# Expert phase of the ViT tower: hidden layer computed already transposed, with static weight slots chosen by branches, and the block pipeline shortened by one stage

A Trainium2 kernel in raw Bass, reviewed for correctness before it was run.

## The reference

~~~python
import numpy as np
import jax
import jax.numpy as jnp
def _softmax(x, axis=-1):
    return jax.nn.softmax(x, axis=axis)
def _gelu(x):
    return jax.nn.gelu(x, approximate=True)
def _silu(x):
    return jax.nn.silu(x)
def _sigmoid(x):
    return jax.nn.sigmoid(x)
def _layernorm(x, axis=-1, eps=1e-05):
    m = jnp.mean(x, axis=axis, keepdims=True)
    v = jnp.var(x, axis=axis, keepdims=True)
    return (x - m) / jnp.sqrt(v + eps)
def _scatter_add(tgt, idx, src, axis=0):
    return tgt.at[idx].add(src)
def _segment_sum(src, seg, n):
    return jax.ops.segment_sum(src, seg, n)
kernel_name = 'mk_vit_tower_d1_tok_img768_r4_f1c994'
def setup_inputs(seed: int=0):
    np.random.seed(seed)
    _w = jnp.asarray
    def _rec_inputs():
        import jax
        import jax.numpy as jnp
        _rk = jax.random.key(seed)
        x = -0.00016672 + 0.999947 * jax.random.normal(jax.random.fold_in(_rk, 1), (64, 3, 96, 96), jnp.float32)
        return x
    x = _rec_inputs()
    def _L0_tok_setup():
        import jax, jax.numpy as jnp
        import numpy as np
        IMG = 96
        PATCH = 16
        C = 3
        PROJ = 192
        NUM_PATCHES = (IMG // PATCH) ** 2
        FLAT = C * PATCH * PATCH
        BATCH = 64
        def _patchify(x):
            B, c, H, Wd = x.shape
            hp, wp = (H // PATCH, Wd // PATCH)
            x = x.reshape(B, c, hp, PATCH, wp, PATCH)
            x = x.transpose(0, 2, 4, 1, 3, 5)
            return x.reshape(B, hp * wp, c * PATCH * PATCH)
        key = jax.random.key(seed)
        k1, k2, k3, k4 = jax.random.split(key, 4)
        x = jax.random.normal(k1, (BATCH, C, IMG, IMG), dtype=jnp.float32)
        bound = 1.0 / np.sqrt(FLAT)
        W = jax.random.uniform(k2, (PROJ, FLAT), minval=-bound, maxval=bound, dtype=jnp.float32)
        b = jax.random.uniform(k3, (PROJ,), minval=-bound, maxval=bound, dtype=jnp.float32)
        pos_emb = jax.random.normal(k4, (NUM_PATCHES, PROJ), dtype=jnp.float32)
        return {'x': x, 'W': W, 'b': b, 'pos_emb': pos_emb}
    _L0_tok_all = _L0_tok_setup()
    _L0_tok_in = {k: v for k, v in _L0_tok_all.items() if k in ('W', 'b', 'pos_emb')}
    del _L0_tok_all
    def _L0_attn_setup():
        import jax, jax.numpy as jnp
        import numpy as np
        from jax import lax
        B_SZ, L, D, N, R = (1, 1024, 192, 16, 48)
        def _soft_clamp(x, lo=0.0001, hi=10.0):
            center = (hi + lo) / 2.0
            half_range = (hi - lo) / 2.0
            return center + half_range * jnp.tanh((x - center) / half_range)
        key = jax.random.key(seed)
        ks = jax.random.split(key, 6)
        x = jax.random.normal(ks[0], (B_SZ, L, D), jnp.float32)
        A_log = jnp.log(jnp.broadcast_to(jnp.arange(1, N + 1, dtype=jnp.float32), (D, N)))
        D_param = jnp.ones((D,), jnp.float32)
        W_bc = jax.random.normal(ks[1], (D, 2 * N), jnp.float32) / np.sqrt(D).astype(np.float32)
        W_dt = jax.random.normal(ks[2], (D, R), jnp.float32) / np.sqrt(D).astype(np.float32)
        W_dtp = jax.random.normal(ks[3], (R, D), jnp.float32) / np.sqrt(R).astype(np.float32)
        dt = jax.random.uniform(ks[4], (D,), jnp.float32, 0.001, 0.1)
        dt = jnp.clip(dt, 0.0001)
        b_dt = dt + jnp.log(-jnp.expm1(-dt))
        rms_scale = jnp.ones((D,), jnp.float32)
        return {'x': x, 'A_log': A_log, 'D_param': D_param, 'W_bc': W_bc, 'W_dt': W_dt, 'W_dtp': W_dtp, 'b_dt': b_dt, 'rms_scale': rms_scale}
    _L0_attn_all = _L0_attn_setup()
    _L0_attn_in = {k: v for k, v in _L0_attn_all.items() if k in ('A_log', 'D_param', 'W_bc', 'W_dt', 'W_dtp', 'b_dt', 'rms_scale')}
    del _L0_attn_all
    def _L0_ffn_setup():
        import jax, jax.numpy as jnp
        import numpy as np
        G, E = (4, 8)
        KG, KE = (2, 2)
        D, M = (192, 768)
        SCALE = 0.02
        def _combine_weights(xf, Wg, bg, Wge, bge):
            N = xf.shape[0]
            glog = xf @ Wg + bg
            gtop, gidx = jax.lax.top_k(glog, KG)
            ggate = jax.nn.softmax(gtop, axis=-1)
            elog_all = jnp.einsum('nd,gde->nge', xf, Wge) + bge
            elog = jnp.take_along_axis(elog_all, gidx[:, :, None], axis=1)
            etop, eidx = jax.lax.top_k(elog, KE)
            egate = jax.nn.softmax(etop, axis=-1)
            w = ggate[:, :, None] * egate
            flat = gidx[:, :, None] * E + eidx
            comb = jnp.zeros((N, G * E), xf.dtype).at[jnp.arange(N)[:, None, None], flat].add(w)
            return comb
        key = jax.random.key(seed)
        ks = jax.random.split(key, 8)
        x = jax.random.normal(ks[0], (1, 128, D), jnp.float32)
        Wg = jax.random.normal(ks[1], (D, G), jnp.float32) * SCALE
        bg = jnp.zeros((G,), jnp.float32)
        Wge = jax.random.normal(ks[2], (G, D, E), jnp.float32) * SCALE
        bge = jnp.zeros((G, E), jnp.float32)
        W1 = jax.random.normal(ks[3], (G * E, D, M), jnp.float32) * SCALE
        b1 = jnp.zeros((G * E, M), jnp.float32)
        W2 = jax.random.normal(ks[4], (G * E, M, D), jnp.float32) * SCALE
        b2 = jnp.zeros((G * E, D), jnp.float32)
        return {'x': x, 'Wg': Wg, 'bg': bg, 'Wge': Wge, 'bge': bge, 'W1': W1, 'b1': b1, 'W2': W2, 'b2': b2}
    _L0_ffn_all = _L0_ffn_setup()
    _L0_ffn_in = {k: v for k, v in _L0_ffn_all.items() if k in ('Wg', 'bg', 'Wge', 'bge', 'W1', 'b1', 'W2', 'b2')}
    del _L0_ffn_all
    return {'x': x, 'L0_tok_W': _L0_tok_in['W'], 'L0_tok_b': _L0_tok_in['b'], 'L0_tok_pos_emb': _L0_tok_in['pos_emb'], 'L0_attn_A_log': _L0_attn_in['A_log'], 'L0_attn_D_param': _L0_attn_in['D_param'], 'L0_attn_W_bc': _L0_attn_in['W_bc'], 'L0_attn_W_dt': _L0_attn_in['W_dt'], 'L0_attn_W_dtp': _L0_attn_in['W_dtp'], 'L0_attn_b_dt': _L0_attn_in['b_dt'], 'L0_attn_rms_scale': _L0_attn_in['rms_scale'], 'L0_ffn_Wg': _L0_ffn_in['Wg'], 'L0_ffn_bg': _L0_ffn_in['bg'], 'L0_ffn_Wge': _L0_ffn_in['Wge'], 'L0_ffn_bge': _L0_ffn_in['bge'], 'L0_ffn_W1': _L0_ffn_in['W1'], 'L0_ffn_b1': _L0_ffn_in['b1'], 'L0_ffn_W2': _L0_ffn_in['W2'], 'L0_ffn_b2': _L0_ffn_in['b2']}
def reference(x, L0_tok_W, L0_tok_b, L0_tok_pos_emb, L0_attn_A_log, L0_attn_D_param, L0_attn_W_bc, L0_attn_W_dt, L0_attn_W_dtp, L0_attn_b_dt, L0_attn_rms_scale, L0_ffn_Wg, L0_ffn_bg, L0_ffn_Wge, L0_ffn_bge, L0_ffn_W1, L0_ffn_b1, L0_ffn_W2, L0_ffn_b2):
    import jax
    import jax.numpy as jnp
    def _L0_tok_ref(x, W, b, pos_emb):
        import jax, jax.numpy as jnp
        import numpy as np
        IMG = 96
        PATCH = 16
        C = 3
        PROJ = 192
        NUM_PATCHES = (IMG // PATCH) ** 2
        FLAT = C * PATCH * PATCH
        BATCH = 64
        def _patchify(x):
            B, c, H, Wd = x.shape
            hp, wp = (H // PATCH, Wd // PATCH)
            x = x.reshape(B, c, hp, PATCH, wp, PATCH)
            x = x.transpose(0, 2, 4, 1, 3, 5)
            return x.reshape(B, hp * wp, c * PATCH * PATCH)
        flat = _patchify(x)
        encoded = jnp.einsum('bnf,df->bnd', flat, W) + b + pos_emb[None, :, :]
        return encoded
    def _L0_attn_ref(x, A_log, D_param, W_bc, W_dt, W_dtp, b_dt, rms_scale):
        import jax, jax.numpy as jnp
        import numpy as np
        from jax import lax
        B_SZ, L, D, N, R = (1, 1024, 192, 16, 48)
        def _soft_clamp(x, lo=0.0001, hi=10.0):
            center = (hi + lo) / 2.0
            half_range = (hi - lo) / 2.0
            return center + half_range * jnp.tanh((x - center) / half_range)
        n = A_log.shape[1]
        A = -jnp.exp(A_log)
        bc = x @ W_bc
        B_sel, C_sel = (bc[..., :n], bc[..., n:])
        delta = jax.nn.softplus(x @ W_dt @ W_dtp + b_dt)
        delta = delta * lax.rsqrt(jnp.mean(delta * delta, axis=-1, keepdims=True) + 1e-06) * rms_scale
        delta = _soft_clamp(delta, 0.0001, 10.0)
        dE = delta[..., None]
        half = 0.5 * dE * A
        denom = 1.0 - half
        A_bar = (1.0 + half) / denom
        B_bar = jnp.sqrt(dE) * B_sel[:, :, None, :] / denom
        x_prev = jnp.concatenate([jnp.zeros_like(x[:, :1]), x[:, :-1]], axis=1)
        x_in = 0.5 * (x + x_prev)
        Bx = B_bar * x_in[..., None]
        def op(left, right):
            a_l, b_l = left
            a_r, b_r = right
            return (a_r * a_l, a_r * b_l + b_r)
        _, all_h = lax.associative_scan(op, (A_bar, Bx), axis=1)
        y = jnp.sum(C_sel[:, :, None, :] * all_h, axis=-1)
        return y + D_param * x
    def _L0_ffn_ref(x, Wg, bg, Wge, bge, W1, b1, W2, b2):
        import jax, jax.numpy as jnp
        import numpy as np
        G, E = (4, 8)
        KG, KE = (2, 2)
        D, M = (192, 768)
        SCALE = 0.02
        def _combine_weights(xf, Wg, bg, Wge, bge):
            N = xf.shape[0]
            glog = xf @ Wg + bg
            gtop, gidx = jax.lax.top_k(glog, KG)
            ggate = jax.nn.softmax(gtop, axis=-1)
            elog_all = jnp.einsum('nd,gde->nge', xf, Wge) + bge
            elog = jnp.take_along_axis(elog_all, gidx[:, :, None], axis=1)
            etop, eidx = jax.lax.top_k(elog, KE)
            egate = jax.nn.softmax(etop, axis=-1)
            w = ggate[:, :, None] * egate
            flat = gidx[:, :, None] * E + eidx
            comb = jnp.zeros((N, G * E), xf.dtype).at[jnp.arange(N)[:, None, None], flat].add(w)
            return comb
        shp = x.shape
        xf = x.reshape(-1, D)
        comb = _combine_weights(xf, Wg, bg, Wge, bge)
        h = jax.nn.gelu(jnp.einsum('nd,edm->nem', xf, W1) + b1, approximate=False)
        y = jnp.einsum('nem,emd->ned', h, W2) + b2
        out = jnp.einsum('ne,ned->nd', comb, y)
        return out.reshape(shp)
    h = _L0_tok_ref(x, L0_tok_W, L0_tok_b, L0_tok_pos_emb)
    h = h + _L0_attn_ref(_layernorm(h, axis=-1), L0_attn_A_log, L0_attn_D_param, L0_attn_W_bc, L0_attn_W_dt, L0_attn_W_dtp, L0_attn_b_dt, L0_attn_rms_scale)
    h = h + _L0_ffn_ref(_layernorm(h, axis=-1), L0_ffn_Wg, L0_ffn_bg, L0_ffn_Wge, L0_ffn_bge, L0_ffn_W1, L0_ffn_b1, L0_ffn_W2, L0_ffn_b2)
    return h
_drawn_inputs = setup_inputs
def setup_inputs(seed=0):
    import zlib
    import numpy as np
    out = dict(_drawn_inputs(seed))
    spreads = {'L0_attn_D_param': (1.0, 0.2),
     'L0_attn_rms_scale': (1.0, 0.6),
     'L0_ffn_bg': (0.0, 0.8),
     'L0_ffn_bge': (0.0, 0.478),
     'L0_ffn_b1': (0.0, 0.8),
     'L0_ffn_b2': (0.0, 0.363)}
    factors = {'L0_tok_b': 2.671, 'L0_ffn_Wg': 2.715, 'L0_ffn_W1': 3.19, 'L0_ffn_W2': 2.923}
    for name, (base, spread) in spreads.items():
        noise = np.random.default_rng([zlib.crc32(name.encode()), seed]).standard_normal(out[name].shape)
        drawn = base * np.exp(spread * noise) if base else spread * noise
        out[name] = jnp.asarray(drawn.astype(out[name].dtype))
    for name, factor in factors.items():
        out[name] = (out[name] * factor).astype(out[name].dtype)
    return out
~~~

## The kernel before

This version passed the check below.

Parts that the change does not touch are left out, as marked.

~~~python
from contextlib import ExitStack
import concourse.bass as bass
from concourse import mybir
F32 = mybir.dt.float32
F32R = mybir.dt.float32r
BF16 = mybir.dt.bfloat16
I32 = mybir.dt.int32
ACT = mybir.ActivationFunctionType
ALU = mybir.AluOpType
AX_X = mybir.AxisListType.X
LN2 = 0.6931471805599453
BATCH, CH, IMG, PATCH = 64, 3, 96, 16
HP = IMG // PATCH
WP = IMG // PATCH
SEQ = HP * WP
D = 192
NST = 16
RANK = 48
FLAT = CH * PATCH * PATCH
TOK = BATCH * SEQ
Q = 4
QB = BATCH // Q
QT = QB * SEQ
HT = QT // 2
TP = QB * HP
NCH = FLAT // 128
DB = D // 64
UC = 8
PAD = SEQ + 1
GROUPS, PER = 4, 8
NE = GROUPS * PER
M = 768
MC = M // 128
NR = GROUPS + NE
ROWW = D + NE
TOPK = 4
BLK = 128
NBLK = 104
SETR = 4
LO, HI = 0.0001, 10.0
CEN, HALF = (HI + LO) / 2, (HI - LO) / 2
DUPB = (0, 2, 4, 6, 0, 2)
WRING = 4
def tower(nc, t, out):
    ctx = ExitStack()
    with ctx:
        def sb(name, shape, dt=F32):
            return ctx.enter_context(nc.sbuf_tensor(name, shape, dt))
        def sem(name):
            return ctx.enter_context(nc.semaphore(name))
        rows_dram = nc.dram_tensor("rows_dram", (TOK + BLK, ROWW), F32, kind="Internal").ap()
        acc_dram = nc.dram_tensor("acc_dram", (TOK + BLK, D), F32, kind="Internal").ap()
        ps = ctx.enter_context(nc.psum_tensor("ps", [128, 8, 512], F32))
# ... lines 54 to 63 left out
        def sb(name, shape, dt=F32):
            return early.enter_context(nc.sbuf_tensor(name, shape, dt))
# ... lines 66 to 157 left out
        NCONST = 19
        NMADE = 24
        U = DB * UC
        ROUTE = 26
        HTS = HT // SEQ
# ... lines 163 to 176 left out
        def _(sp):
            n = [0]
            def load(dst, src):
                sp.dma_start(dst, src).then_inc(s["const_in"], 16)
                n[0] += 1
            img = t["x"].rearrange("(q b) c (h p) w -> q b h c (p w)", q=Q, h=HP)
# ... lines 183 to 203 left out
            assert n[0] == NCONST, n
            sp.dma_start(rows_dram[TOK:TOK + BLK, :], zero[:]).then_inc(s["pad_set"], 16)
            sp.dma_start(acc_dram[TOK:TOK + BLK, :], zero[:, 0:D]).then_inc(s["pad_set"], 16)
            with sp.Fori(0, Q) as q:
                for c in range(CH):
# ... lines 209 to 221 left out
        def _(pool):
            n = [0]
            def made(ins):
                n[0] += 1
                ins.then_inc(s["made"], 1)
                pool.wait_ge(s["made"], n[0])
            def cut(ap, pattern, base, mult, op=ALU.is_ge, fill=0.0):
                made(pool.affine_select(out=ap, in_=ap, compare_op=op, fill=fill, base=base,
                                        pattern=pattern, channel_multiplier=mult))
# ... lines 231 to 286 left out
        def _(act):
            for j in range(NCH):
                act.wait_ge(s["turned"], j + 1)
                act.activation(w_t[:, j, :], ps[:, j % 4, 0:D], ACT.Copy).then_inc(s["copied"], 1)
            act.wait_ge(s["turned"], NCH + 1)
            act.wait_ge(s["set_dve"], 1)
            act.activation(abias[:], ps[:, 7, 0:UC * DB], ACT.Identity, bias=cols[:, 0:1], scale=-0.5)\
                .then_inc(s["copied"], 1)
            with act.Fori(0, Q) as q:
# ... lines 296 to 375 left out
                act.wait_ge(s["comb_t"], q + 1)
                act.activation(combt[:].rearrange("e (b g) r -> e b (g r)", b=2), ps[0:NE, 0:2, 0:HT], ACT.Copy)\
                    .then_inc(s["comb_c"], 1)
                act.wait_ge(s["comb_c"], q + 1)
                act.sem_inc(s["quarter_done"], 1)
                act.wait_ge(s["quarter_done"], (q + 1) * 5)
        @block.tensor
        def _(pe):
            pe.wait_ge(s["const_in"], 16 * (NCONST))
            pe.wait_ge(s["made"], NMADE)
            for j in range(NCH):
                if j >= 4:
                    pe.wait_ge(s["copied"], j - 3)
                for a in range(2):
                    last = pe.transpose(ps[:, j % 4, a * 96:a * 96 + 96], w_in[:, a, j * 128:(j + 1) * 128], ident[0:96, 0:96])
                last.then_inc(s["turned"], 1)
            pe.transpose(ps[:, 7, 0:UC * DB], alog[:], ident[0:UC * DB, 0:UC * DB]).then_inc(s["turned"], 1)
            pe.wait_ge(s["copied"], NCH + 1)
            pe.wait_ge(s["set_dve"], 5)
            with pe.Fori(0, Q) as q:
                pe.wait_ge(s["x_split"], (q + 1) * CH)
                def patches(g):
                    if g >= 2:
                        pe.wait_ge(s["patch_c"], q * WP + g - 1)
                    for j in range(NCH):
                        src = x_p[:, g, j * 128:(j + 1) * 128]
                        last = pe.transpose(ps[:, 2 * (g % 2) + j // 3, (j % 3) * TP:(j % 3 + 1) * TP], src, ident[0:TP, 0:TP])
                    last.then_inc(s["patch_t"], 1)
                patches(0)
# ... lines 405 to 412 left out
                pe.wait_ge(s["xn_done"], q + 1)
                pe.matmul(ps[0:TP, 7, 0:D], shift[:], xn[:, WP - 1, :], start=True, stop=True).then_inc(s["shifted"], 1)
                turn_tokens(pe, xn)
                pe.wait_ge(s["xn_c"], q + 1)
# ... lines 417 to 429 left out
                for g in range(WP):
                    for kc, p in ((0, 128), (1, 64)):
                        last = pe.matmul(ps[0:TP, 2, g * 32:g * 32 + 32], xnt[0:p, kc, :].rearrange("p (r g) -> p g r", g=WP)[:, g, :],
                                         wbc[0:p, kc, :], start=(kc == 0), stop=(kc == 1), skip_group_check=True)
                last.then_inc(s["bc_pe"], 1)
                pe.wait_ge(s["z_act"], q + 1)
                pe.wait_ge(s["rep_act"], q * 2 + 1)
                for g in range(WP):
                    last = pe.matmul(ps[0:TP, 3 + g // 2, (g % 2) * D:(g % 2 + 1) * D],
                                     zt[:].rearrange("p (r g) -> p g r", g=WP)[:, g, :], wdtp[:], start=True, stop=True)
                    if g % 2:
                        last.then_inc(s["dt_pe"], 1)
                for i in range(2 * DB):
# ... lines 443 to 451 left out
                    for g in range(WP):
                        last = pe.transpose(ps[:, DUPB[i] + g // 3, (g % 3) * TP:(g % 3 + 1) * TP],
                                            src[:, g * DB + k].rearrange("p a c -> p (a c)"), ident[0:TP, 0:TP])
                    last.then_inc(s["dup_pe"], 1)
                pe.wait_ge(s["dup_lo"], (q + 1) * 6)
                def spread(i):
                    k, c = divmod(i, UC)
                    for src, bank, free, done in ((ru, 6, "unit_w", "unit_ru"), (rd, 4, "unit_a", "unit_rd")):
                        if i >= 1:
                            pe.wait_ge(s[free], q * U + i)
                        for b in range(2):
                            last = pe.matmul(ps[:, bank + b, 0:HT], sel[:, c, :], src[:, k, b * HT:(b + 1) * HT], start=True, stop=True)
                        last.then_inc(s[done], 1)
                def gather_y(i):
                    k, c = divmod(i, UC)
                    pe.wait_ge(s["unit_c"], q * U + i + 1)
                    if c == 0 and k >= 2:
                        pe.wait_ge(s["y_c"], q * DB + k - 1)
                    for b in range(2):
# ... lines 471 to 483 left out
                pe.wait_ge(s["unit_a"], (q + 1) * U)
                pe.sem_inc(s["passed"], 1)
                for g in range(WP):
                    for k in range(DB):
                        last = pe.transpose(ps[0:TP, 4 + g // 2, (g % 2) * D + 64 * k:(g % 2) * D + 64 * k + 64],
                                            yt[:, k, :].rearrange("p (r g) -> p g r", g=WP)[:, g, :], ident[0:64, 0:64])
                last.then_inc(s["y_t"], 1)
                pe.wait_ge(s["x2_done"], q + 1)
                turn_tokens(pe, row, "x2_t")
                pe.wait_ge(s["x2_c"], q + 1)
                for g in range(WP):
                    for kc, p in ((0, 128), (1, 64)):
                        last = pe.matmul(ps[0:TP, 7, g * NR:(g + 1) * NR], xnt[0:p, kc, g * TP:(g + 1) * TP], wrt[0:p, kc, :],
                                         start=(kc == 0), stop=(kc == 1), skip_group_check=True)
                last.then_inc(s["log_pe"], 1)
                pe.wait_ge(s["route"], q * ROUTE + ROUTE - 2)
                pe.matmul(ps[:, 2, 0:(WP + 1) * NE], tri[:], mask[:].rearrange("p g e -> p (g e)"), start=True, stop=False,
                          skip_group_check=True)
                for g in range(WP):
                    last = pe.matmul(ps[:, 2, (g + 1) * NE:(WP + 1) * NE], ones[:],
                                     mask[:, g, :].unsqueeze(1).to_broadcast([TP, WP - g, NE]), start=False, stop=(g == WP - 1),
                                     skip_group_check=True)
                last.then_inc(s["cnt_pe"], 1)
                for g in range(WP):
                    last = pe.transpose(ps[0:NE, g // 3, (g % 3) * TP:(g % 3 + 1) * TP], row[:, g, D:ROWW], ident[0:TP, 0:TP])
                last.then_inc(s["comb_t"], 1)
                pe.wait_ge(s["comb_c"], q + 1)
                for g in range(WP):
                    last = pe.matmul(ps[0:TP, 4 + g // 2, (g % 2) * D:(g % 2 + 1) * D], combt[:, g, :], b2[:], start=True, stop=True)
                last.then_inc(s["b2_pe"], 1)
                pe.wait_ge(s["b2_pe"], q + 1)
                pe.sem_inc(s["quarter_done"], 1)
                pe.wait_ge(s["quarter_done"], (q + 1) * 5)
        @block.vector
        def _(dve):
# ... lines 519 to 538 left out
            with dve.Fori(0, Q) as q:
# ... lines 540 to 544 left out
                dve.wait_ge(s["emb_sum"], q * 3 + 3)
                def norm(src, dst, steps, roots, done):
                    for g in range(WP):
                        last = dve.bn_stats(st6[:, g, :], src[:, g, :])
                    last.then_inc(s[steps], 1)
                    dve.wait_ge(s[steps], q * 3 + 1)
                    dve.sem_inc(s["passed"], 1)
                    for g in range(WP):
                        last = dve.bn_aggr(mv[:, g, :], st6[:, g, :])
# ... lines 554 to 557 left out
                    for g in range(WP):
                        last = dve.tensor_scalar(dst[:, g, 0:D], src[:, g, :], mv[:, g, 0:1], rs[:, g:g + 1], ALU.subtract, ALU.mult)
                    last.then_inc(s[done], 1)
                norm(h, xn, "ln", "ln_act", "xn_done")
# ... lines 562 to 567 left out
                dve.wait_ge(s["bc_dve"], q * 3 + 1)
                dve.tensor_tensor(bcp[:], bc[:, :, 0:NST], bc[:, :, NST:2 * NST], ALU.mult).then_inc(s["bc_dve"], 1)
                dve.wait_ge(s["bc_dve"], q * 3 + 2)
                dve.tensor_reduce(cb[:], bcp[:], AX_X, ALU.add).then_inc(s["bc_dve"], 1)
# ... lines 572 to 582 left out
                for g in range(WP):
                    last = dve.scalar_tensor_tensor(out=w1m[:, g, :], in0=dl[:, g, :], scalar=rs[:, g:g + 1], in1=rms[:],
                                                    op0=ALU.mult, op1=ALU.mult)
                last.then_inc(s["rms_dve"], 1)
                dve.wait_ge(s["gate_act"], q * 3 + 3)
                dve.wait_ge(s["xs_done"], q + 1)
                dve.scalar_tensor_tensor(out=ex[:], in0=sq[:], scalar=0.25, in1=xs[:], op0=ALU.mult, op1=ALU.mult)\
                    .then_inc(s["u_done"], 1)
                for i in range(2 * DB):
                    dst, k = (rd, ru)[i // DB], i % DB
                    b = DUPB[i]
                    dve.wait_ge(s["dup_hi"], q * 6 + i + 1)
                    part = dst[64:128, k, :].rearrange("p (r b g) -> p b g r", b=2, g=3)
                    dve.tensor_tensor(part, ps[64:128, b:b + 2, 0:HT].rearrange("p b (g r) -> p b g r", g=3), part.bitcast(F32),
                                      ALU.subtract).then_inc(s["dup_lo"], 1)
                def inputs(i):
# ... lines 599 to 601 left out
                    dve.tensor_tensor(tokens(wt[:, i % 2]).rearrange("p (b s) c -> p b s c", b=2),
                                      ps[:, 6:8, 0:HT].rearrange("p b (s c) -> p b s c", c=SEQ),
                                      brep[:].rearrange("p (b s c) -> p b s c", b=2, c=SEQ), ALU.mult).then_inc(s["unit_w"], 1)
                def outputs(i):
                    dve.wait_ge(s["unit_s"], q * U + i + 1)
                    if i >= 3:
                        dve.wait_ge(s["unit_y"], q * U + i - 2)
                    dve.tensor_tensor(cs[:, i % 3, :].rearrange("p (s c) -> p s c", c=SEQ), tokens(s_t[:, i % 2]),
                                      crep[:].rearrange("p (s c) -> p s c", c=SEQ), ALU.mult).then_inc(s["unit_c"], 1)
                inputs(0)
                for i in range(U):
# ... lines 613 to 617 left out
                    dve.wait_ge(s["unit_a"], q * U + i + 1)
                    dve.tensor_tensor_scan(s_t[:, i % 2, :], dt_[:, i % 2, :], at[:, i % 2, :], 0.0, ALU.add, ALU.mult)\
                        .then_inc(s["unit_s"], 1)
                outputs(U - 1)
                dve.wait_ge(s["skip_pool"], q + 1)
                for g in range(WP):
                    last = dve.scalar_tensor_tensor(out=th[:, g, :], in0=ex[:, g, :], scalar=cb[:, g:g + 1], in1=xs[:, g, :],
                                                    op0=ALU.mult, op1=ALU.add)
                last.then_inc(s["skip"], 1)
                dve.wait_ge(s["skip"], q * 2 + 1)
# ... lines 628 to 641 left out
                WG = WP * GROUPS
# ... lines 643 to 651 left out
                for x, cmp, up, rk, selx, w, n_ in ((gl, gcmp[:], upper4, grk, gsel, WP, GROUPS), (el, ecmp, upper, erk, esel, WG, PER)):
                    big = [TP, w, n_, n_]
                    link(dve.tensor_tensor(cmp, x[:].unsqueeze(2).to_broadcast(big), x[:].unsqueeze(3).to_broadcast(big), ALU.is_gt))
                    link(dve.tensor_tensor(cmp.rearrange("p w i j -> p w (i j)"), cmp.rearrange("p w i j -> p w (i j)"),
                                           up[:].rearrange("p i j -> p (i j)").unsqueeze(1).to_broadcast([TP, w, n_ * n_]), ALU.mult))
                    dve.tensor_reduce(rk[:, 0], cmp, AX_X, ALU.add)
                    link(dve.tensor_reduce(rk[:, 1], cmp.rearrange("p w i j -> p w j i"), AX_X, ALU.add))
                    link(dve.tensor_tensor(rk[:, 0], rk[:, 0], rk[:, 1], ALU.subtract))
                    link(dve.tensor_tensor(rk[:, 0], rk[:, 0], rank_i[:, 0:n_].unsqueeze(1).to_broadcast([TP, w, n_]), ALU.add))
                    link(dve.tensor_scalar(selx[:], rk[:, 0], 2.0, None, ALU.is_lt))
                dve.wait_ge(s["route_act"], q + 1)
                dve.tensor_tensor(gp[:], gp[:], gsel[:], ALU.mult)
                link(dve.tensor_tensor(ep[:], ep[:], esel[:], ALU.mult))
                dve.tensor_reduce(gz[:], gp[:], AX_X, ALU.add)
                link(dve.tensor_reduce(ez[:], ep[:], AX_X, ALU.add))
                dve.reciprocal(gz[:], gz[:])
                link(dve.reciprocal(ez[:], ez[:]))
                link(dve.tensor_tensor(fac[:], gp[:], gz[:].unsqueeze(2).to_broadcast([TP, WP, GROUPS]), ALU.mult))
                fac24 = fac[:].rearrange("p w g -> p (w g)")
                link(dve.tensor_tensor(fac24, fac24, ez[:], ALU.mult))
                chosen = maskf[:, bass.ds(q * WP, WP), :]
                dve.tensor_tensor(row[:, :, D:ROWW].rearrange("p w (g e) -> p w g e", g=GROUPS), ep[:].rearrange("p (w g) e -> p w g e", g=GROUPS),
                                  fac[:].unsqueeze(3).to_broadcast([TP, WP, GROUPS, PER]), ALU.mult)
                dve.tensor_tensor(chosen.rearrange("p w (g e) -> p (w g) e", g=GROUPS), esel[:],
                                  gsel[:].rearrange("p w g -> p (w g)").unsqueeze(2).to_broadcast([TP, WG, PER]), ALU.mult)
                link(dve.tensor_tensor(mask[:, 0:WP, :].rearrange("p w (g e) -> p (w g) e", g=GROUPS), esel[:],
                                       gsel[:].rearrange("p w g -> p (w g)").unsqueeze(2).to_broadcast([TP, WG, PER]), ALU.mult))
                assert m[0] == ROUTE - 2, m
                dve.wait_ge(s["cnt_pe"], q + 1)
                link(dve.tensor_tensor(rank[:, bass.ds(q * WP, WP), :], ps[0:TP, 2, 0:WP * NE].rearrange("p (w e) -> p w e", w=WP),
                                       carry[0:TP].unsqueeze(1).to_broadcast([TP, WP, NE]), ALU.add))
                link(dve.tensor_tensor(carry[:], carry[:], ps[:, 2, WP * NE:(WP + 1) * NE], ALU.add))
# ... lines 684 to 687 left out
                dve.wait_ge(s["res"], (q + 1) * 6)
                dve.sem_inc(s["quarter_done"], 1)
                dve.wait_ge(s["quarter_done"], (q + 1) * 5)
        early.close()
        def lb(name, shape, dt=F32):
            return ctx.enter_context(nc.sbuf_tensor(name, shape, dt))
        NG = Q * WP
# ... lines 695 to 697 left out
        endb = lb("endb", [128, NE])
        first = lb("first", [128, NE])
        key = lb("key", [TP, NG, NE])
        top = lb("top", [TP, NG, 8])
        slot_i = lb("slot_i", [TP, NG, TOPK], I32)
        at_i = lb("at_i", [TP, 2, NG * TOPK], I32)
        at_f = lb("at_f", [TP, 2, NG * TOPK])
        is_row = lb("is_row", [TP, 8, BLK], F32R)
        is_blk = lb("is_blk", [TP, 8, NBLK], F32R)
        passed_e = lb("passed_e", [128, NE])
        e_col = lb("e_col", [128, 1])
        e_tab = lb("e_tab", [1, 128], I32)
        ring_tab = lb("ring_tab", [1, 128], I32)
        end_tab = lb("end_tab", [1, NE], I32)
        empty = lb("empty", [128, NBLK])
        ix = lb("ix", [128, NBLK + SETR], I32)
        ixg = lb("ixg", [128, SETR], I32)
        ixs = lb("ixs", [128, SETR], I32)
        xg = lb("xg", [128, SETR, ROWW])
        xa = lb("xa", [128, 2, BLK])
        xb = lb("xb", [65, 2, BLK])
        w1a = lb("w1a", [128, WRING, M])
        w1b = lb("w1b", [65, WRING, M])
        w2 = lb("w2", [128, WRING, MC, D])
        hg = lb("hg", [128, 2, M])
        ht = lb("ht", [128, 2, M])
        ys = lb("ys", [128, 2, D])
        for n_ in ("tab", "oh", "oh_used", "e_t", "ready", "gathered0", "gathered1", "gathered2", "gathered3", "col",
                   "added", "x_t", "x_e", "h_pe", "h_act", "ht_pe", "ht_dve", "y_pe", "y_dve",
                   "w_in0", "w_in1", "w_in2", "w_in3", "w_ready", "out_done", "b1_one"):
            s[n_] = sem("p2_" + n_)
        gathered = [s[f"gathered{j}"] for j in range(SETR)]
        w_in_ = [s[f"w_in{j}"] for j in range(WRING)]
        MH = M // 2
        block2 = ctx.enter_context(nc.Block())
        @block2.sync
        def _(sp):
            def load_expert(e, j):
                one = (lambda ap: ap[e]) if isinstance(e, int) else (lambda ap: ap[bass.ds(e, 1)][0])
                w1, w2_, b1 = one(t["L0_ffn_W1"]), one(t["L0_ffn_W2"]), one(t["L0_ffn_b1"])
                sp.dma_start(w1a[:, j, :], w1[0:128, :]).then_inc(w_in_[j], 16)
                sp.dma_start(w1b[0:64, j, :], w1[128:D, :]).then_inc(w_in_[j], 16)
                sp.dma_start(w1b[64:65, j, :], b1.rearrange("(a m) -> a m", a=1)).then_inc(w_in_[j], 16)
                sp.dma_start(w2[:, j, :, :], w2_.rearrange("(c p) d -> p c d", p=128)).then_inc(w_in_[j], 16)
            for e in range(WRING):
                load_expert(e, e)
                if e >= 1:
                    sp.wait_ge(w_in_[e - 1], 64)
                    sp.sem_inc(s["w_ready"], 1)
            sp.wait_ge(s["ready"], 1)
            with sp.Fori(1, NE // WRING) as r:
                for j in range(WRING):
                    end = sp.value_load(end_tab[0:1, bass.ds((r - 1) * WRING + j, 1)], min_val=1, max_val=NBLK)
                    sp.wait_ge(s["y_pe"], end)
                    load_expert(r * WRING + j, j)
                    sp.wait_ge(w_in_[(j - 1) % WRING], 64 * r if j == 0 else 64 * (r + 1))
                    sp.sem_inc(s["w_ready"], 1)
            sp.wait_ge(w_in_[WRING - 1], 64 * (NE // WRING))
            sp.sem_inc(s["w_ready"], 1)
            sp.wait_ge(s["added"], 16 * NBLK)
            sp.dma_start(out.rearrange("b s d -> (b s) d"), acc_dram[0:TOK, :]).then_inc(s["out_done"], 16)
            sp.wait_ge(s["out_done"], 16)
        @block2.gpsimd
        def _(pool):
            def column(ring, t_, j):
                pool.tensor_copy(ring[:, j:j + 1], ix[:, bass.ds(t_, 1)]).then_inc(s["col"], 1)
            def gather(t_, j, cols):
                column(ixg, t_, j)
                pool.wait_ge(s["col"], cols)
                pool.sem_inc(s["passed"], 1)
                pool.indirect_dma_start(xg[:, j, :], None, rows_dram, bass.IndirectOffsetOnAxis(ixg[:, j:j + 1], 0))\
                    .then_inc(gathered[j], 16)
            pool.wait_ge(s["ready"], 1)
            for j in range(SETR):
                gather(j, j, j + 1)
            with pool.Fori(0, NBLK // SETR) as r:
                for j in range(SETR):
                    if j > 0:
                        pool.wait_ge(s["added"], (r * SETR + j) * 16)
                    column(ixs, r * SETR + j, j)
                    pool.wait_ge(s["y_dve"], r * SETR + j + 1)
                    gather(r * SETR + j + SETR, j, (r * SETR + j + 1) * 2 + SETR)
                    pool.indirect_dma_start(acc_dram, bass.IndirectOffsetOnAxis(ixs[:, j:j + 1], 0), ys[:, j % 2, :], None,
                                            compute_op=ALU.add).then_inc(s["added"], 16)
                pool.wait_ge(s["added"], (r + 1) * SETR * 16)
                pool.sem_inc(s["passed"], 1)
            for j in range(SETR):
                pool.wait_ge(gathered[j], 16 * (NBLK // SETR + 1))
        def in_steps(eng, step):
            for i in range(SETR):
                step(i, i)
            with eng.Fori(0, NBLK // SETR - 2) as r:
                for j in range(SETR):
                    step(r * SETR + j + SETR, j)
            for i in range(NBLK - SETR, NBLK + 2):
                step(i, i % SETR)
        @block2.scalar
        def _(act):
            act.wait_ge(s["b1_one"], 1)
            def step(t_, j):
                fixed = isinstance(t_, int)
                if fixed and t_ == 0:
                    x_out(0, 0)
                if not fixed or t_ < NBLK:
                    act.wait_ge(s["h_pe"], t_ + 1)
                    if not fixed or t_ >= 2:
                        act.wait_ge(s["ht_pe"], t_ - 1)
                    b = 1 + 2 * (j % 2)
                    act.activation(hg[:, j % 2, :].rearrange("p (b m) -> p b m", b=2), ps[:, b:b + 2, 0:MH], ACT.Gelu)\
                        .then_inc(s["h_act"], 1)
                if not fixed or t_ + 1 < NBLK:
                    x_out(t_ + 1, (j + 1) % 2)
            def x_out(t_, j):
                act.wait_ge(s["x_t"], t_ + 1)
                if not (isinstance(t_, int) and t_ < 2):
                    act.wait_ge(s["h_pe"], t_ - 1)
                act.activation(xa[:, j, :], ps[:, 0, 0:BLK], ACT.Copy)
                act.activation(xb[0:64, j, :], ps[0:64, 0, BLK:2 * BLK], ACT.Copy).then_inc(s["x_e"], 1)
            in_steps(act, step)
        @block2.tensor
        def _(pe):
            pe.wait_ge(s["e_t"], 1)
            pe.transpose(ps[0:1, 1, 0:128], e_col[:], ident[:]).then_inc(s["e_t"], 1)
            for g in range(NG):
                for k in range(TOPK):
                    i = g * TOPK + k
                    pe.wait_ge(s["oh"], i + 1)
                    pe.matmul(ps[:, 0, 0:NBLK], is_row[:, i % 8, :], is_blk[:, i % 8, :], start=(i == 0), stop=(i == NG * TOPK - 1))\
                        .then_inc(s["oh_used"], 1)
            pe.wait_ge(s["ready"], 1)
            def turn_x(t_, j):
                n = (t_ // SETR + 1) * 16 if isinstance(t_, int) else None
                if n is not None:
                    pe.wait_ge(gathered[j], n)
                else:
                    pe.wait_ge(gathered[j], (t_ - j) * (16 // SETR) + 16)
                if not (isinstance(t_, int) and t_ == 0):
                    pe.wait_ge(s["x_e"], t_)
                pe.sem_inc(s["passed"], 1)
                pe.transpose(ps[:, 0, 0:BLK], xg[:, j, 0:128], ident[:])
                pe.transpose(ps[0:64, 0, BLK:2 * BLK], xg[:, j, 128:D], ident[:]).then_inc(s["x_t"], 1)
            def step(t_, j):
                fixed = isinstance(t_, int)
                if fixed and t_ == 0:
                    turn_x(0, 0)
                if not fixed or t_ < NBLK:
                    e = pe.value_load(e_tab[0:1, bass.ds(t_, 1)], min_val=0, max_val=NE - 1)
                    place = pe.value_load(ring_tab[0:1, bass.ds(t_, 1)], min_val=0, max_val=WRING - 1)
                    pe.wait_ge(s["w_ready"], e + 1)
                    pe.wait_ge(s["x_e"], t_ + 1)
                    if not fixed or t_ >= 2:
                        pe.wait_ge(s["h_act"], t_ - 1)
                    b = 1 + 2 * (j % 2)
                    for half in range(2):
                        pe.matmul(ps[:, b + half, 0:MH], xa[:, j % 2, :], w1a[:, bass.ds(place, 1), half * MH:(half + 1) * MH]
                                  .rearrange("p a m -> p (a m)"), start=True, stop=False)
                        last = pe.matmul(ps[:, b + half, 0:MH], xb[:, j % 2, :], w1b[:, bass.ds(place, 1), half * MH:(half + 1) * MH]
                                         .rearrange("p a m -> p (a m)"), start=False, stop=True)
                    last.then_inc(s["h_pe"], 1)
                if not fixed or t_ >= 2:
                    place = pe.value_load(ring_tab[0:1, bass.ds(t_ - 2, 1)], min_val=0, max_val=WRING - 1)
                    pe.wait_ge(s["ht_dve"], t_ - 1)
                    if not fixed or t_ >= 3:
                        pe.wait_ge(s["y_dve"], t_ - 2)
                    for c in range(MC):
                        last = pe.matmul(ps[:, 7, 0:D], ht[:, j % 2, c * BLK:(c + 1) * BLK], w2[:, bass.ds(place, 1), c, :]
                                         .rearrange("p a d -> p (a d)"), start=(c == 0), stop=(c == MC - 1))
                    last.then_inc(s["y_pe"], 1)
                if not fixed or t_ + 1 < NBLK:
                    turn_x(t_ + 1, (j + 1) % SETR)
                if not fixed or 1 <= t_ <= NBLK:
                    pe.wait_ge(s["h_act"], t_)
                    if not fixed or t_ >= 2:
                        pe.wait_ge(s["ht_dve"], t_ - 1)
                    for c in range(MC):
                        last = pe.transpose(ps[:, 5 + c // 3, (c % 3) * BLK:(c % 3 + 1) * BLK], hg[:, (j - 1) % 2, c * BLK:(c + 1) * BLK], ident[:])
                    last.then_inc(s["ht_pe"], 1)
            in_steps(pe, step)
        @block2.vector
        def _(dve):
            n = [0]
            def link(ins):
                n[0] += 1
                ins.then_inc(s["tab"], 1)
                dve.wait_ge(s["tab"], n[0])
            dve.memset(xb[64:65, :, :], 1.0).then_inc(s["b1_one"], 1)
            link(dve.tensor_scalar(cnt_i[:], carry[:], float(BLK - 1), None, ALU.add))
            link(dve.tensor_scalar(nblk_i[:], cnt_i[:], 7, None, ALU.arith_shift_right))
            link(dve.tensor_copy(nblk[:], nblk_i[:]))
            link(dve.tensor_scalar(nblk[:], nblk[:], 1.0, None, ALU.max))
            link(dve.tensor_tensor_scan(endb[:], nblk[:], zero[:, 0:NE], 0.0, ALU.add, ALU.add))
            link(dve.tensor_tensor(first[:], endb[:], nblk[:], ALU.subtract))
            link(dve.tensor_scalar(first[:], first[:], float(BLK), 1.0, ALU.mult, ALU.add))
            link(dve.tensor_scalar(passed_e[:], endb[:], iota_p[:, 0:1], None, ALU.is_le))
            link(dve.tensor_reduce(e_col[:], passed_e[:], AX_X, ALU.add))
            dve.tensor_scalar(e_col[:], e_col[:], float(NE - 1), None, ALU.min).then_inc(s["e_t"], 1)
            dve.tensor_copy(end_tab[:], endb[0:1, :])
            link(dve.tensor_tensor(key[:], rank[:], first[0:TP].unsqueeze(1).to_broadcast([TP, NG, NE]), ALU.add))
            link(dve.tensor_tensor(key[:], key[:], maskf[:], ALU.mult))
            for g in range(NG):
                last = dve.max(top[:, g, :], key[:, g, :])
            link(last)
            link(dve.tensor_scalar(slot_i[:], top[:, :, 0:TOPK], -1.0, None, ALU.add))
            flat = slot_i[:].rearrange("p g k -> p (g k)")
            dve.tensor_scalar(at_i[:, 0, :], flat, BLK - 1, None, ALU.bitwise_and)
            link(dve.tensor_scalar(at_i[:, 1, :], flat, 7, None, ALU.arith_shift_right))
            link(dve.tensor_copy(at_f[:], at_i[:]))
            dve.wait_ge(s["e_t"], 2)
            link(dve.tensor_copy(e_tab[:], ps[0:1, 1, 0:128]))
            dve.tensor_scalar(ring_tab[:], e_tab[:], WRING - 1, None, ALU.bitwise_and)
            for g in range(NG):
                for k in range(TOPK):
                    i = g * TOPK + k
                    if i >= 8:
                        dve.wait_ge(s["oh_used"], i - 7)
                    dve.tensor_scalar(is_row[:, i % 8, :], iota[0:TP, :], at_f[:, 0, i:i + 1], None, ALU.is_equal)
                    dve.tensor_scalar(is_blk[:, i % 8, :], iota[0:TP, 0:NBLK], at_f[:, 1, i:i + 1], tok_id[:, g:g + 1],
                                      ALU.is_equal, ALU.mult).then_inc(s["oh"], 1)
            dve.wait_ge(s["oh_used"], NG * TOPK)
            link(dve.tensor_scalar(empty[:], ps[:, 0, 0:NBLK], 0.0, pad_id[:, 0:1], ALU.is_equal, ALU.mult))
            dve.tensor_scalar(ix[:, NBLK:], zero[:, 0:SETR], 0.0, pad_id[:, 0:1], ALU.mult, ALU.add)
            link(dve.scalar_tensor_tensor(out=empty[:], in0=ps[:, 0, 0:NBLK], scalar=-1.0, in1=empty[:], op0=ALU.add, op1=ALU.add))
            link(dve.tensor_scalar(ix[:, NBLK:], zero[:, 0:SETR], pad_id[:, 0:1], -1.0, ALU.add, ALU.add))
            dve.tensor_copy(ix[:, 0:NBLK], empty[:]).then_inc(s["ready"], 1)
            def step(t_, j):
                fixed = isinstance(t_, int)
                if not fixed or 1 <= t_ <= NBLK:
                    dve.wait_ge(s["ht_pe"], t_)
                    if not fixed or t_ >= 3:
                        dve.wait_ge(s["y_pe"], t_ - 2)
                    dve.tensor_copy(ht[:, (j - 1) % 2, :].rearrange("p (b m) -> p b m", b=2), ps[:, 5:7, 0:MH]).then_inc(s["ht_dve"], 1)
                if not fixed or t_ >= 2:
                    e = dve.value_load(e_tab[0:1, bass.ds(t_ - 2, 1)], min_val=0, max_val=NE - 1)
                    dve.wait_ge(s["y_pe"], t_ - 1)
                    if not fixed or t_ >= 4:
                        dve.wait_ge(s["added"], 16 * (t_ - 3))
                    dve.tensor_scalar(ys[:, j % 2, :], ps[:, 7, 0:D], xg[:, (j - 2) % SETR, bass.ds(e + D, 1)], None, ALU.mult)\
                        .then_inc(s["y_dve"], 1)
            in_steps(dve, step)
_INS = ["x", "L0_tok_W", "L0_tok_b", "L0_tok_pos_emb", "L0_attn_A_log", "L0_attn_D_param", "L0_attn_W_bc",
        "L0_attn_W_dt", "L0_attn_W_dtp", "L0_attn_b_dt", "L0_attn_rms_scale", "L0_ffn_Wg", "L0_ffn_bg",
        "L0_ffn_Wge", "L0_ffn_bge", "L0_ffn_W1", "L0_ffn_b1", "L0_ffn_W2", "L0_ffn_b2"]
def kernel(**inputs):
    import numpy as _np
    import concourse.bacc as _bacc
    from concourse import mybir as _mybir
    from concourse.bass_utils import run_bass_kernel_spmd as _run
    nc = _bacc.Bacc("TRN2", target_bir_lowering=False, num_devices=1)
    arrays, t = {}, {}
    for name in _INS:
        a = _np.ascontiguousarray(inputs[name])
        arrays[f"in_{name}"] = a
        t[name] = nc.dram_tensor(f"in_{name}", a.shape, _mybir.dt.from_np(a.dtype), kind="ExternalInput").ap()
    out = nc.dram_tensor("out_0", (BATCH, SEQ, D), F32, kind="ExternalOutput").ap()
    tower(nc, t, out)
    r = _run(nc, [arrays], core_ids=[0])
    return r.results[0]["out_0"]
~~~

## The change

The expert loop used to compute the hidden activations token-major, apply Gelu, transpose them on TensorE and copy them back with VectorE before the second layer. The new version makes the weights the stationary operand, so the first layer comes out with hidden units on partitions and Gelu writes `ht` directly. That removes `hg`, six transposes and one large copy per block. The freed PSUM banks double-buffer the input transposes and the outputs, the second layer runs one step after the first instead of two, and the scatter-add is issued ahead of the next gather.

~~~diff
--- before.py
+++ after.py
@@ -718,13 +718,12 @@
         xb = lb("xb", [65, 2, BLK])
         w1a = lb("w1a", [128, WRING, M])
         w1b = lb("w1b", [65, WRING, M])
         w2 = lb("w2", [128, WRING, MC, D])
-        hg = lb("hg", [128, 2, M])
         ht = lb("ht", [128, 2, M])
         ys = lb("ys", [128, 2, D])
         for n_ in ("tab", "oh", "oh_used", "e_t", "ready", "gathered0", "gathered1", "gathered2", "gathered3", "col",
-                   "added", "x_t", "x_e", "h_pe", "h_act", "ht_pe", "ht_dve", "y_pe", "y_dve",
+                   "added", "x_t", "x_e", "h_pe", "h_act", "y_pe", "y_dve",
                    "w_in0", "w_in1", "w_in2", "w_in3", "w_ready", "out_done", "b1_one"):
             s[n_] = sem("p2_" + n_)
         gathered = [s[f"gathered{j}"] for j in range(SETR)]
         w_in_ = [s[f"w_in{j}"] for j in range(WRING)]
@@ -774,46 +773,47 @@
                 for j in range(SETR):
                     if j > 0:
                         pool.wait_ge(s["added"], (r * SETR + j) * 16)
                     column(ixs, r * SETR + j, j)
+                    pool.wait_ge(s["col"], (r * SETR + j) * 2 + SETR + 1)
                     pool.wait_ge(s["y_dve"], r * SETR + j + 1)
-                    gather(r * SETR + j + SETR, j, (r * SETR + j + 1) * 2 + SETR)
+                    pool.sem_inc(s["passed"], 1)
                     pool.indirect_dma_start(acc_dram, bass.IndirectOffsetOnAxis(ixs[:, j:j + 1], 0), ys[:, j % 2, :], None,
                                             compute_op=ALU.add).then_inc(s["added"], 16)
+                    gather(r * SETR + j + SETR, j, (r * SETR + j + 1) * 2 + SETR)
                 pool.wait_ge(s["added"], (r + 1) * SETR * 16)
                 pool.sem_inc(s["passed"], 1)
             for j in range(SETR):
                 pool.wait_ge(gathered[j], 16 * (NBLK // SETR + 1))
         def in_steps(eng, step):
             for i in range(SETR):
                 step(i, i)
-            with eng.Fori(0, NBLK // SETR - 2) as r:
+            with eng.Fori(0, NBLK // SETR - 1) as r:
                 for j in range(SETR):
                     step(r * SETR + j + SETR, j)
-            for i in range(NBLK - SETR, NBLK + 2):
-                step(i, i % SETR)
+            step(NBLK, 0)
         @block2.scalar
         def _(act):
             act.wait_ge(s["b1_one"], 1)
+            def x_out(t_, j):
+                act.wait_ge(s["x_t"], t_ + 1)
+                if not (isinstance(t_, int) and t_ < 2):
+                    act.wait_ge(s["h_pe"], t_ - 1)
+                act.activation(xa[:, j, :], ps[:, 5 * j, 0:BLK], ACT.Copy)
+                act.activation(xb[0:64, j, :], ps[0:64, 5 * j, BLK:2 * BLK], ACT.Copy).then_inc(s["x_e"], 1)
             def step(t_, j):
                 fixed = isinstance(t_, int)
                 if fixed and t_ == 0:
                     x_out(0, 0)
                 if not fixed or t_ < NBLK:
                     act.wait_ge(s["h_pe"], t_ + 1)
                     if not fixed or t_ >= 2:
-                        act.wait_ge(s["ht_pe"], t_ - 1)
+                        act.wait_ge(s["y_pe"], t_ - 1)
                     b = 1 + 2 * (j % 2)
-                    act.activation(hg[:, j % 2, :].rearrange("p (b m) -> p b m", b=2), ps[:, b:b + 2, 0:MH], ACT.Gelu)\
+                    act.activation(ht[:, j % 2, :].rearrange("p (b m) -> p b m", b=2), ps[:, b:b + 2, 0:MH], ACT.Gelu)\
                         .then_inc(s["h_act"], 1)
                 if not fixed or t_ + 1 < NBLK:
                     x_out(t_ + 1, (j + 1) % 2)
-            def x_out(t_, j):
-                act.wait_ge(s["x_t"], t_ + 1)
-                if not (isinstance(t_, int) and t_ < 2):
-                    act.wait_ge(s["h_pe"], t_ - 1)
-                act.activation(xa[:, j, :], ps[:, 0, 0:BLK], ACT.Copy)
-                act.activation(xb[0:64, j, :], ps[0:64, 0, BLK:2 * BLK], ACT.Copy).then_inc(s["x_e"], 1)
             in_steps(act, step)
         @block2.tensor
         def _(pe):
             pe.wait_ge(s["e_t"], 1)
@@ -825,18 +825,32 @@
                     pe.matmul(ps[:, 0, 0:NBLK], is_row[:, i % 8, :], is_blk[:, i % 8, :], start=(i == 0), stop=(i == NG * TOPK - 1))\
                         .then_inc(s["oh_used"], 1)
             pe.wait_ge(s["ready"], 1)
             def turn_x(t_, j):
-                n = (t_ // SETR + 1) * 16 if isinstance(t_, int) else None
-                if n is not None:
-                    pe.wait_ge(gathered[j], n)
+                if isinstance(t_, int):
+                    pe.wait_ge(gathered[j], (t_ // SETR + 1) * 16)
                 else:
                     pe.wait_ge(gathered[j], (t_ - j) * (16 // SETR) + 16)
-                if not (isinstance(t_, int) and t_ == 0):
-                    pe.wait_ge(s["x_e"], t_)
+                if not isinstance(t_, int) or t_ >= 2:
+                    pe.wait_ge(s["x_e"], t_ - 1)
                 pe.sem_inc(s["passed"], 1)
-                pe.transpose(ps[:, 0, 0:BLK], xg[:, j, 0:128], ident[:])
-                pe.transpose(ps[0:64, 0, BLK:2 * BLK], xg[:, j, 128:D], ident[:]).then_inc(s["x_t"], 1)
+                pe.transpose(ps[:, 5 * (j % 2), 0:BLK], xg[:, j, 0:128], ident[:])
+                pe.transpose(ps[0:64, 5 * (j % 2), BLK:2 * BLK], xg[:, j, 128:D], ident[:]).then_inc(s["x_t"], 1)
+            def hidden(b, x, k):
+                for c in range(MC):
+                    dst = ps[:, b + c // 3, (c % 3) * BLK:(c % 3 + 1) * BLK]
+                    pe.matmul(dst, w1a[:, k, c * 128:(c + 1) * 128], xa[:, x, :], start=True, stop=False)
+                    last = pe.matmul(dst, w1b[:, k, c * 128:(c + 1) * 128], xb[:, x, :], start=False, stop=True)
+                last.then_inc(s["h_pe"], 1)
+            def output(b, x, k):
+                for c in range(MC):
+                    last = pe.matmul(ps[:, b, 0:D], ht[:, x, c * BLK:(c + 1) * BLK], w2[:, k, c, :],
+                                     start=(c == 0), stop=(c == MC - 1))
+                last.then_inc(s["y_pe"], 1)
+            def at_place(place, layer, b, x):
+                for k in range(WRING):
+                    with pe.If(place == k):
+                        layer(b, x, k)
             def step(t_, j):
                 fixed = isinstance(t_, int)
                 if fixed and t_ == 0:
                     turn_x(0, 0)
@@ -846,33 +860,19 @@
                     pe.wait_ge(s["w_ready"], e + 1)
                     pe.wait_ge(s["x_e"], t_ + 1)
                     if not fixed or t_ >= 2:
                         pe.wait_ge(s["h_act"], t_ - 1)
-                    b = 1 + 2 * (j % 2)
-                    for half in range(2):
-                        pe.matmul(ps[:, b + half, 0:MH], xa[:, j % 2, :], w1a[:, bass.ds(place, 1), half * MH:(half + 1) * MH]
-                                  .rearrange("p a m -> p (a m)"), start=True, stop=False)
-                        last = pe.matmul(ps[:, b + half, 0:MH], xb[:, j % 2, :], w1b[:, bass.ds(place, 1), half * MH:(half + 1) * MH]
-                                         .rearrange("p a m -> p (a m)"), start=False, stop=True)
-                    last.then_inc(s["h_pe"], 1)
-                if not fixed or t_ >= 2:
-                    place = pe.value_load(ring_tab[0:1, bass.ds(t_ - 2, 1)], min_val=0, max_val=WRING - 1)
-                    pe.wait_ge(s["ht_dve"], t_ - 1)
+                    pe.sem_inc(s["passed"], 1)
+                    at_place(place, hidden, 1 + 2 * (j % 2), j % 2)
+                if not fixed or t_ + 1 < NBLK:
+                    turn_x(t_ + 1, (j + 1) % SETR)
+                if not fixed or t_ >= 1:
+                    place = pe.value_load(ring_tab[0:1, bass.ds(t_ - 1, 1)], min_val=0, max_val=WRING - 1)
+                    pe.wait_ge(s["h_act"], t_)
                     if not fixed or t_ >= 3:
                         pe.wait_ge(s["y_dve"], t_ - 2)
-                    for c in range(MC):
-                        last = pe.matmul(ps[:, 7, 0:D], ht[:, j % 2, c * BLK:(c + 1) * BLK], w2[:, bass.ds(place, 1), c, :]
-                                         .rearrange("p a d -> p (a d)"), start=(c == 0), stop=(c == MC - 1))
-                    last.then_inc(s["y_pe"], 1)
-                if not fixed or t_ + 1 < NBLK:
-                    turn_x(t_ + 1, (j + 1) % SETR)
-                if not fixed or 1 <= t_ <= NBLK:
-                    pe.wait_ge(s["h_act"], t_)
-                    if not fixed or t_ >= 2:
-                        pe.wait_ge(s["ht_dve"], t_ - 1)
-                    for c in range(MC):
-                        last = pe.transpose(ps[:, 5 + c // 3, (c % 3) * BLK:(c % 3 + 1) * BLK], hg[:, (j - 1) % 2, c * BLK:(c + 1) * BLK], ident[:])
-                    last.then_inc(s["ht_pe"], 1)
+                    pe.sem_inc(s["passed"], 1)
+                    at_place(place, output, 6 + (j - 1) % 2, (j - 1) % 2)
             in_steps(pe, step)
         @block2.vector
         def _(dve):
             n = [0]
@@ -920,19 +920,14 @@
             link(dve.tensor_scalar(ix[:, NBLK:], zero[:, 0:SETR], pad_id[:, 0:1], -1.0, ALU.add, ALU.add))
             dve.tensor_copy(ix[:, 0:NBLK], empty[:]).then_inc(s["ready"], 1)
             def step(t_, j):
                 fixed = isinstance(t_, int)
-                if not fixed or 1 <= t_ <= NBLK:
-                    dve.wait_ge(s["ht_pe"], t_)
+                if not fixed or t_ >= 1:
+                    e = dve.value_load(e_tab[0:1, bass.ds(t_ - 1, 1)], min_val=0, max_val=NE - 1)
+                    dve.wait_ge(s["y_pe"], t_)
                     if not fixed or t_ >= 3:
-                        dve.wait_ge(s["y_pe"], t_ - 2)
-                    dve.tensor_copy(ht[:, (j - 1) % 2, :].rearrange("p (b m) -> p b m", b=2), ps[:, 5:7, 0:MH]).then_inc(s["ht_dve"], 1)
-                if not fixed or t_ >= 2:
-                    e = dve.value_load(e_tab[0:1, bass.ds(t_ - 2, 1)], min_val=0, max_val=NE - 1)
-                    dve.wait_ge(s["y_pe"], t_ - 1)
-                    if not fixed or t_ >= 4:
-                        dve.wait_ge(s["added"], 16 * (t_ - 3))
-                    dve.tensor_scalar(ys[:, j % 2, :], ps[:, 7, 0:D], xg[:, (j - 2) % SETR, bass.ds(e + D, 1)], None, ALU.mult)\
+                        dve.wait_ge(s["added"], 16 * (t_ - 2))
+                    dve.tensor_scalar(ys[:, (j - 1) % 2, :], ps[:, 6 + (j - 1) % 2, 0:D], xg[:, (j - 1) % SETR, bass.ds(e + D, 1)], None, ALU.mult)\
                         .then_inc(s["y_dve"], 1)
             in_steps(dve, step)
 _INS = ["x", "L0_tok_W", "L0_tok_b", "L0_tok_pos_emb", "L0_attn_A_log", "L0_attn_D_param", "L0_attn_W_bc",
         "L0_attn_W_dt", "L0_attn_W_dtp", "L0_attn_b_dt", "L0_attn_rms_scale", "L0_ffn_Wg", "L0_ffn_bg",
~~~

## The check

The check is the build for the chip, then a run in the instruction-level simulator with its race detector on. The run must end, and the outputs must be finite and agree with the reference within bounds. The ways it can end:

A. it passes
B. a data race: two accesses to the same memory (SBUF, PSUM or DRAM) that nothing orders, a PSUM bank conflict among them
C. a semaphore race: a wait that different increments can meet, or an increment or clear that is not ordered with a wait and can change what the wait sees
D. deadlock or hang: instructions wait on each other for ever, whether the build finds the cycle, the simulator stops, or the run times out
E. NaN or inf turns up in an output or on the way
F. wrong values: finite, but they differ from the reference by more than the check allows
G. a read of memory that was never written or still holds another tile's data, or an access out of bounds
H. the build refuses the kernel: no space, an operand or instruction that the hardware rules do not allow, or a check of the builder such as low-precision accumulation
I. the chip stops the program with an error

## The review, before the run

**Layout of the new first layer.** `hidden` multiplies `w1a[:, k, c*128:(c+1)*128]` (K=128, M=128) by `xa[:, x, :]`. This gives hidden units on partitions and tokens on columns. The second matmul has K=65, and row 64 pairs `b1` with the ones row of `xb`. Chunk c lands in bank `b + c // 3`, column `(c%3)*128`. Gelu over `ps[:, b:b+2, 0:MH]` puts it at `ht[:, c*128...]`, the layout the old transpose and copy produced, and `w2[:, k, c, :]` matches it.

**Accumulation groups.** Three two-matmul groups share a bank, but each closes before the next `start=True`. The Trainium skill's PSUM page says a starting matmul clears written bits over the bank, not data, so finished chunks survive. Earlier code with this shape (`bc`, router logits) passes `skip_group_check=True` and `hidden` does not. Sequential closed groups should not need it, though it is not proven here.

**PSUM banks.**
- Banks 0 and 5, input transposes: `turn_x(t)` waits `x_e >= t-1`, so `x_out(t-2)` has finished with the same bank.
- Banks 1–2 and 3–4, hidden: `hidden(t)` waits `h_act >= t-1`, so Gelu of t-2 is done.
- Banks 6 and 7, outputs: output of block t-1 waits `y_dve >= t-2`, so block t-3 has been read.
- Bank 0 is released from the one-hot phase by `ready`.

**SBUF rings.**
- `xa`/`xb`: `x_out(t)` waits `h_pe >= t-1`, so `hidden(t-2)` is done.
- `ht`: Gelu(t) waits `y_pe >= t-1`; the output of block t waits `h_act >= t+1`.
- `ys`: for block b = t-1, VectorE waits `added >= 16*(t-2)`, exactly scatters 0..b-2.
- `xg`: `gather(b+4)` follows `y_dve >= b+1`, which covers the VectorE scale read and, through the chain, the transposes.
- `ixs` and `ixg`: reuse is covered by `added >= 16*t` and by `y_dve`.

**Pool counts.** Four initial gathers leave `col` = 4. Block t's scatter column makes it 2t+5, and the wait is `(r*SETR+j)*2+SETR+1`. The gather column makes it 2t+6, matching `(t+1)*2+SETR`. Only one scatter is in flight at a time, so a partial count on `added` cannot satisfy a wait.

**Loop tail.** `Fori(0, NBLK // SETR - 1)` covers t = 4..103, then `step(NBLK, 0)`. The dynamic step 103 also runs `turn_x(104, 0)` and `x_out(104, 0)`. The former waits `gathered[0] >= 104*4+16 = 432`; that semaphore receives 27 gathers × 16 = 432. The extra gather depends on block 100, whose output has already been issued. Its padding rows are initialised, and nothing consumes the extra `xa`. Step 104 uses slot 3, bank 7 and parity 1, correct for block 103.

**Deadlock.** TensorE runs hidden(t), turn_x(t+1), output(t-1). ScalarE runs Gelu(t), then x_out(t+1). Gelu(t) needs output(t-2), issued a step earlier, and hidden(t+1) needs x_out(t+1), for which everything is already issued. `gather(t+1)` needs VectorE block t-3, which is behind outputs already issued.

**Weight ring.** Readiness of expert e requires loading e+1 to be issued, hence `y_pe >= end[e-3]`. Every expert has at least one block, so the first block of e has index at least `end[e-3]+2`. Outputs through t-2 are already issued when hidden(t) starts, so the wait can be met. Slots are overwritten only after `y_pe >= end`, which covers both layers.

**Branches.** `with pe.If(place == k)` tests four values, `place` is limited to 0..3, and exactly one body runs. Each body increments `h_pe` or `y_pe` once and contains only static addresses, so no register value is created inside an untaken branch. `sem_inc(passed)` settles the waits before the branch.

**Least trusted place:** `at_place`, which relies on the builder accepting engine-level `If` with an equality test inside `Fori`, followed by the unskipped group check in `hidden`.

Chances: A 80%, B 4%, C 2%, D 3%, E 1%, F 2%, G 1%, H 6%, I 1%.

Forecast: A.

## The result

The version passed the check.

## Why

The version passed, so what follows traces why the lines shown hold. No variant with a line removed was run; each slip below is reasoning, marked not run.

**First layer in PSUM.** `hidden` issues, for each chunk, a matmul with `start=True, stop=False` and at once its partner with `start=False, stop=True`. Three chunks share a bank. The Trainium skill's page "PSUM — Partial Sum Buffer" says a starting matmul clears written bits over the whole bank but leaves the data. A finished chunk therefore keeps its sum. Issuing all the `w1a` halves first and all the `w1b` halves afterwards would have lost the `w1a` part of the first two chunks in each bank (not run).

**Layout.** Chunk c goes to bank `b + c // 3`, columns `(c % 3) * 128`. Gelu reads `ps[:, b:b + 2, 0:MH]` with MH = 384 and fills `ht` in chunk order, which `output` slices as `c * BLK`. `w2[:, k, c, :]` uses the same order.

**Banks.** Input transposes use 0 and 5, hidden uses 1–4, outputs use 6 and 7, so the sets are disjoint. TensorE and ScalarE agree on the transpose bank through `5 * (j % 2)` and `5 * j`, because ScalarE already passes j modulo 2. `turn_x(t)` waits for `x_e` at `t_ - 1`, so block t-2 has left that bank. `hidden(t)` waits for `h_act` at `t_ - 1`. Output of block t-1 waits for `y_dve` at `t_ - 2`, so block t-3 has been read.

**`ht` and `ys`.** Gelu of block t waits for `y_pe` at `t_ - 1`, so output t-2 has finished with the same half. VectorE, writing `ys` for block t-1, waits for `added` at `16 * (t_ - 2)`, which is scatters 0 to t-3. Keeping the old `16 * (t_ - 3)` after the stage was shortened would have left scatter 101 able to read `ys` while step 104 overwrote it (not run).

**Pool order.** The scatter now comes before the gather's column copy, so the single old wait no longer covers `ixs`. The new `pool.wait_ge(s["col"], (r * SETR + j) * 2 + SETR + 1)` restores it. Before block t the count is 2t+4; the scatter column makes it 2t+5 and the gather column 2t+6. Without that wait, nothing would order the index copy before the DMA that reads it (not run). Scatters stay one at a time through the `added` waits.

**Loop ends.** `Fori(0, NBLK // SETR - 1)` has 25 trips. With r from 0 to 24 and t = 4r+j+4, it covers blocks 4 to 103, and `step(NBLK, 0)` finishes block 103. The last trip also turns block 104. Its wait is 104·4+16 = 432, and `gathered[0]` receives 1+26 = 27 gathers of 16, again 432. That gather follows block 100, whose output TensorE issues at step 101, before the turn at step 103. The index column exists because `ix` has `NBLK + SETR` columns.

**Weight ring.** For e from 3 to 30, `w_ready` reaches e+1 only after the load of expert e+1 is issued, which needs `y_pe` at `end[e-3]`. Experts 0 to 2 need no `y_pe`, and expert 31, with no load after it, needs `y_pe` at `end[27]` for its own load. The first block of e is t = end[e-1], at least end[e-3]+2. Before hidden(t), outputs through t-2 are already issued, so `y_pe` can reach t-1, at least one more than needed.

**Branches.** `ring_tab` is masked to 0..3, the four `pe.If` tests are exclusive, and every body increments `h_pe` or `y_pe` exactly once. An increment per tested k would have broken every later count (not run).

The evidence does not settle what each `sem_inc(s["passed"], 1)` contributes, how much time any wait costs, or whether the version is faster.

## On a chip

The Trainium skill's page "ScalarE: Activation LUTs" describes the chip's Gelu as a piecewise cubic table with its own error budget. The skill's page "DMA: Bandwidth & Descriptors" also says an accumulating scatter with a repeated index in one DMA keeps only one addend. Whether the padding indices are distinct rests on the definition of `pad_id`, which is among the lines left out.

## The review in hindsight

The forecast was right. What decided it was closing each reused buffer with a count: `ys` against "exactly scatters 0..b-2", the `col` values 2t+5 and 2t+6, and the surplus block 104 where the wait of 432 meets 27 gathers of 16. The deadlock argument for the weight ring was also worked out with `end[e-3]+2` instead of being waved through.

The doubtful place it named, the builder's handling of `pe.If` and the unskipped group check in `hidden`, was accepted by the check. The review had already argued that closed sequential groups need no skip, and the pass agrees.

One real flaw: "`sem_inc(passed)` settles the waits before the branch" is asserted with no printed line behind it. No wait on `passed` appears in the code shown, so the role of that increment stays unproven.

## What to carry to other kernels

When a pipeline stage is removed, recompute every wait whose count encodes the distance between producer and consumer, and follow the last dynamic trip into any surplus block. When two operations on a queue change places, check whether a wait that covered both index copies still precedes each reader. When several accumulation groups share a PSUM bank, finish each one before the next starting matmul, because on trn2 that matmul clears the written bits of the whole bank in the quadrants it writes.
